# A change to a kernel

A Trainium2 kernel in raw Bass. Each change is traced through the code before it is run; then its result is given, and at the end why.

## The inputs

The reference program's inputs, by name, type and shape:

~~~text
x: float32 [32, 56, 256]
ctx_2048: float32 [32, 1500, 256]
g_xattn: float32 [2]
g_ffn: float32 [2]
L0_xattn_Wq: float32 [256, 256]
L0_xattn_Wg: float32 [256, 256]
L0_xattn_bg: float32 [256]
L0_xattn_Wkv: float32 [512, 256]
L0_xattn_Wo: float32 [256, 256]
L0_ffn_gate_w: float32 [256, 8]
L0_ffn_w_gate_up: float32 [8, 256, 1024]
L0_ffn_w_down: float32 [8, 512, 256]
L0_ffn_shared_gate_up: float32 [256, 1024]
L0_ffn_shared_down: float32 [512, 256]
L1_xattn_wq: float32 [256, 256]
L1_xattn_bq: float32 [256]
L1_xattn_wkv: float32 [512, 256]
L1_xattn_bkv: float32 [512]
L1_xattn_wp: float32 [256, 256]
L1_xattn_bp: float32 [256]
L1_ffn_gate_W_packed: int32 [2048, 128]
L1_ffn_gate_scales: float32 [2048, 8]
L1_ffn_up_W_packed: int32 [2048, 128]
L1_ffn_up_scales: float32 [2048, 8]
L1_ffn_down_W_packed: int32 [256, 1024]
L1_ffn_down_scales: float32 [256, 64]
~~~

## The kernel

This version passes the check below. Parts that the changes do not touch are left out, as marked.

~~~python
from contextlib import ExitStack
import numpy as np
import concourse.bass as bass
from concourse import mybir
F32 = mybir.dt.float32
F32R = mybir.dt.float32r
I32 = mybir.dt.int32
ALU = mybir.AluOpType
ACT = mybir.ActivationFunctionType
AX = mybir.AxisListType
B, L, D, S = 32, 56, 256, 1500
H, HD = 16, 16
P = 128
KC = D // P
HC = P // HD
T = B * L
TT = 2 * L
NT = T // TT
TG = 4 * TT
NG = T // TG
CH = 125
NC = S // CH
CP = 2
NP = NC // CP
CW = D + 4
E, I = 8, 512
IC = I // P
M, MC = 2048, 2048 // P
# ... lines 29 to 34 stand in the diff
class Parts:
    def __init__(self, hi, lo):
        self.hi, self.lo = hi, lo
    def at(self, *index):
        return Parts(self.hi[index], self.lo[index])
def matmul_parts(pe, out, pairs, start=True, stop=True):
    for n, (a, b) in enumerate(pairs):
        passes = ((a.hi, b.lo), (a.hi, b.hi), (a.lo, b.hi))
        for m, (lhs, rhs) in enumerate(passes):
            mm = pe.matmul(out, lhs, rhs, start=(start and n == 0 and m == 0),
                           stop=(stop and n == len(pairs) - 1 and m == 2))
    return mm
class Core:
# ... lines 48 to 54 left out
    def sb(self, name, shape, dt=F32):
        return self.ctx.enter_context(self.nc.sbuf_tensor(name, shape, dt))
    def parts(self, name, shape):
        return Parts(self.sb(name + "_hi", shape, F32R), self.sb(name + "_lo", shape, F32R))
    def ps(self, name, shape):
        return self.ctx.enter_context(self.nc.psum_tensor(name, shape, F32))
    def sem(self, name):
        self.sems.append(self.nc.alloc_semaphore(name=name))
        return self.sems[-1]
# ... lines 64 to 79 left out
def norm_vector(dve, n, x, xn):
# ... lines 81 to 86 left out
    dve.tensor_scalar(n["var"][:, :], n["mv"][:, :, 1], 1e-5, None, ALU.add).then_inc(n["var_done"], 1)
    dve.wait_ge(n["rstd_done"], 1)
    for t in range(NT):
        dve.tensor_scalar(xn[:, t, :], x[:, t, :], n["mv"][:, t, 0:1], n["rstd"][:, t:t + 1],
                          ALU.subtract, ALU.mult).then_inc(n["xn_done"], 1)
# ... lines 92 to 96 left out
def fake_quant(dve, sem, base, src, out, absmax, scale, inverse, n):
# ... lines 98 to 101 left out
    step(dve.tensor_reduce(absmax, src, AX.X, ALU.max, apply_absolute_value=True))
    dve.wait_ge(sem, count[0])
    step(dve.tensor_scalar(scale, absmax, 1.0 / 127.0, 1e-8, ALU.mult, ALU.max))
    dve.wait_ge(sem, count[0])
    step(dve.reciprocal(inverse, scale))
    for first in range(0, n, QG):
        groups = range(first, min(first + QG, n))
        dve.wait_ge(sem, count[0])
        for k in groups:
            step(dve.tensor_scalar(out[:, k, :], src[:, k, :], inverse[:, k:k + 1], MAGIC, ALU.mult, ALU.add))
        dve.wait_ge(sem, count[0])
        for k in groups:
            step(dve.tensor_scalar(out[:, k, :], out[:, k, :], MAGIC, 127.0, ALU.subtract, ALU.min))
        dve.wait_ge(sem, count[0])
        for k in groups:
            step(dve.tensor_scalar(out[:, k, :], out[:, k, :], -127.0, scale[:, k:k + 1], ALU.max, ALU.mult))
# ... lines 118 to 125 left out
def setup(nc, a, K):
    with ExitStack() as ctx:
# ... lines 128 to 134 left out
        banks = [c.ps(f"s_bank{i}", [P, 512]) for i in range(8)]
# ... lines 136 to 138 left out
        full, emptied, quant = c.sem("s_full"), c.sem("s_emptied"), c.sem("s_quant")
        exp_done, min_done, phi_done = c.sem("s_exp"), c.sem("s_min"), c.sem("s_phi")
# ... lines 141 to 148 left out
        split = [m for m in order if isinstance(K["T_" + m], Parts)]
# ... lines 150 to 157 left out
        def _(act):
            with nc.allow_non_contiguous_dma(reason="biases, one value to a partition"):
                for t, v in (("bg", a["L0_xattn_bg"]), ("bq", a["L1_xattn_bq"]),
                             ("bk", a["L1_xattn_bkv"][0:D]), ("bv", a["L1_xattn_bkv"][D:2 * D])):
# ... lines 162 to 168 left out
            for q in range(8):
                act.wait_ge(full, NW + NX + q + 1)
                act.activation(expq[:, q, :], banks[(NW + NX + q) % 8][:, 0:TG], ACT.Exp).then_inc(exp_done, 1)
            for q in range(8):
                k, g = divmod(q, NG)
                act.wait_ge(full, NW + NX + 8 + q + 1)
                act.activation(K["gateT"][:, k, g * TG:(g + 1) * TG], banks[(NW + NX + 8 + q) % 8][:, 0:TG],
                               ACT.Sigmoid, bias=K["bg"][:, k:k + 1]).then_inc(gate_done, 1)
        @block.gpsimd
        def _(pool):
            pool.memset(K["ident"][:, :], 0.0).then_inc(zeroed, 1)
            pool.memset(K["headmask"][:, :], 1.0).then_inc(ones_set, 1)
            pool.memset(K["pairmask"][:, :], 1.0).then_inc(ones_set, 1)
# ... lines 182 to 186 left out
            hm = K["headmask"][:, :].rearrange("p (h n) -> p h n", h=HC)
            pool.affine_select(out=hm, in_=hm, compare_op=ALU.is_ge, fill=0.0, base=0,
                               pattern=[[-HD, HC], [0, L]], channel_multiplier=1).then_inc(masks_set, 1)
            pool.wait_ge(masks_set, 2)
            pool.affine_select(out=hm, in_=hm, compare_op=ALU.is_ge, fill=0.0, base=HD - 1,
                               pattern=[[HD, HC], [0, L]], channel_multiplier=-1).then_inc(masks_set, 1)
            pool.wait_ge(masks_set, 3)
            pool.tensor_copy(K["blockmask"][:, :].rearrange("p (h e) -> p h e", h=HC), hm[:, :, 0:HD]).then_inc(masks_set, 1)
            pm = K["pairmask"][:, :].rearrange("p (j h e) -> p j h e", j=4, h=2)
            pool.affine_select(out=pm[:, :, 0, :], in_=pm[:, :, 0, :], compare_op=ALU.is_ge, fill=0.0, base=L - 1,
                               pattern=[[0, 4], [0, HD]], channel_multiplier=-1).then_inc(masks_set, 1)
            pool.affine_select(out=pm[:, :, 1, :], in_=pm[:, :, 1, :], compare_op=ALU.is_ge, fill=0.0, base=-L,
                               pattern=[[0, 4], [0, HD]], channel_multiplier=1).then_inc(masks_set, 1)
            pool.affine_select(out=K["fold"][:, :], in_=K["fold"][:, :], compare_op=ALU.not_equal, fill=1.0,
                               base=0, pattern=[[-1, L]], channel_multiplier=1).then_inc(masks_set, 1)
            pool.wait_ge(masks_set, 7)
            pool.affine_select(out=K["fold"][:, :], in_=K["fold"][:, :], compare_op=ALU.not_equal, fill=1.0,
                               base=-L, pattern=[[-1, L]], channel_multiplier=1).then_inc(masks_set, 1)
            norm_pool(pool, n)
            for q in range(8):
                pool.wait_ge(exp_done, q + 1)
                pool.tensor_scalar(expq[:, q, :], expq[:, q, :], 1.0, 0.0, ALU.min, ALU.max).then_inc(min_done, 1)
        @block.vector
        def _(dve):
# ... lines 211 to 215 left out
            for i, m in enumerate(order):
                dve.wait_ge(full, i + 1)
                to = K["T_" + m]
                if isinstance(to, Parts):
                    hi, lo = (part[:, :, :].rearrange("p k o -> p (k o)") for part in (to.hi, to.lo))
                    dve.tensor_copy(hi, banks[i % 8][:, :]).then_inc(w_hi, 1)
                    dve.wait_ge(w_hi, split.index(m) + 1)
                    dve.tensor_tensor(lo, banks[i % 8][:, :], hi.bitcast(F32), ALU.subtract).then_inc(emptied, 1)
# ... lines 224 to 229 left out
            for q in range(8):
                k, g = divmod(q, NG)
                dve.wait_ge(min_done, q + 1)
                dve.scalar_tensor_tensor(out=K["phiqT"][:, k, g * TG:(g + 1) * TG], in0=banks[(NW + NX + q) % 8][:, 0:TG],
                                         scalar=0.0, in1=expq[:, q, :], op0=ALU.max, op1=ALU.add).then_inc(phi_done, 1)
# ... lines 235 to 262 left out
def linear_attention(nc, a, K):
    with ExitStack() as ctx:
# ... lines 265 to 282 left out
        gt_bank, s_bank = c.ps("l_gt", [P, 512]), c.ps("l_s", [P, 512])
# ... lines 284 to 288 left out
        k_full, min_done, exp_done, phi_done = c.sem("l_k_full"), c.sem("l_min"), c.sem("l_exp"), c.sem("l_phi")
# ... lines 290 to 310 left out
        def _(pool):
            pool.memset(rows.hi[:, :, D:CW].bitcast(F32), 1.0).then_inc(ones_set, 1)
            pool.memset(rows.lo[:, :, D:CW].bitcast(F32), 0.0).then_inc(ones_set, 1)
            def batch(b, u):
                for g in range(NP):
                    sl = slice(g * CP, (g + 1) * CP)
                    pool.wait_ge(rows_hi, NP * b + g + 1)
                    pool.tensor_tensor(rows.lo[:, sl, 0:D], raw[u][:, sl, :], rows.hi[:, sl, 0:D].bitcast(F32),
                                       ALU.subtract).then_inc(rows_lo, 1)
                    pool.wait_ge(phi_hi, NP * b + g + 1)
                    pool.tensor_tensor(flat(phik.lo[:, sl, :]), phif[:, g % 2, :], flat(phik.hi[:, sl, :]).bitcast(F32),
                                       ALU.subtract).then_inc(phi_lo, 1)
# ... lines 323 to 326 left out
        def _(act):
# ... lines 328 to 331 left out
            def batch(b, n, u, first=False, last=False):
                for g in range(NP):
                    if g + 2 < NP:
                        t_copy(b, g + 2)
                    elif not last:
                        t_copy(b + 1, g + 2 - NP)
                    if g == 4 and not first:
                        act.wait_ge(gt_full, b)
                        act.copy(flat(GT[:, :, :]), gt_bank[:, :]).then_inc(gt_read, 1)
                    act.wait_ge(min_done, NP * b + g + 1)
                    act.activation(expk[:, g % 2, :], expk[:, g % 2, :], ACT.Exp).then_inc(exp_done, 1)
                    if g == 0:
                        act.wait_ge(raw_in[u], 32 * (n + 1))
                    if not first:
                        act.wait_ge(g_part, NP * b - NP + g + 1)
                    act.copy(rows.hi[:, g * CP:(g + 1) * CP, 0:D], raw[u][:, g * CP:(g + 1) * CP, :]).then_inc(rows_hi, 1)
                    act.wait_ge(phi_done, NP * b + g + 1)
                    act.copy(flat(phik.hi[:, g * CP:(g + 1) * CP, :]), phif[:, g % 2, :]).then_inc(phi_hi, 1)
# ... lines 350 to 356 left out
            act.wait_ge(gt_full, B)
            act.copy(flat(GT[:, :, :]), gt_bank[:, :]).then_inc(gt_read, 1)
        @block.vector
        def _(dve):
# ... lines 361 to 364 left out
            def kv_copy(b):
                dve.wait_ge(kv_full, b + 1)
                dve.tensor_tensor(KV[:, :, :], s_bank[:, 0:D].rearrange("p (k e) -> p k e", k=KC),
                                  K["blockmask"][:, :].unsqueeze(1).to_broadcast([P, KC, P]), ALU.mult).then_inc(kv_read, 1)
                for k in range(KC):
                    dve.tensor_scalar(KS[:, k, :], K["blockmask"][:, :], G[:, k, D:D + 1], None, ALU.mult).then_inc(kv_read, 1)
            def nd_use(b):
                dve.wait_ge(nd_full, b + 1)
                dve.tensor_scalar(den[:, :, :], nd[:, :, 1, :], 1e-6, None, ALU.add).then_inc(den_eps, 1)
# ... lines 374 to 376 left out
                dve.tensor_tensor(gden[:, :, :], rden[:, :, :], K["gateT"][:, :, bass.ds(b * L, L)], ALU.mult).then_inc(den_gated, 1)
                dve.wait_ge(den_gated, b + 1)
                dve.tensor_tensor(K["attT"][:, :, bass.ds(b * L, L)], nd[:, :, 0, :], gden[:, :, :], ALU.mult).then_inc(nd_read, 1)
            def t_low(b, g):
                dve.wait_ge(t_hi, NP * b + g + 1)
                cols = slice(g * CP * CH, (g + 1) * CP * CH)
                dve.tensor_tensor(ctxT.lo[:, :, cols], t_bank[g % 2][:, 0:KC * CP * CH].rearrange("p (k n) -> p k n", k=KC),
                                  ctxT.hi[:, :, cols].bitcast(F32), ALU.subtract).then_inc(t_lo, 1)
            def batch(b, first=False, last=False):
                for g in range(NP):
                    if g == 3 and not first:
                        g_copy(b - 1)
                    if g == 5 and not first:
                        kv_copy(b - 1)
                    dve.wait_ge(k_full, NP * b + g + 1)
                    if g >= 2 or not first:
                        dve.wait_ge(phi_done, NP * b + g - 1)
                    dve.tensor_scalar(expk[:, g % 2, :], k_bank[g % 2][0:CH, :], 0.0, None, ALU.min).then_inc(min_done, 1)
                    if g + 2 < NP:
                        t_low(b, g + 2)
                    elif not last:
                        t_low(b + 1, g + 2 - NP)
                    dve.wait_ge(exp_done, NP * b + g + 1)
                    if g >= 2 or not first:
                        dve.wait_ge(phi_lo, NP * b + g - 1)
                    dve.scalar_tensor_tensor(out=phif[:, g % 2, :], in0=k_bank[g % 2][0:CH, :], scalar=0.0,
                                             in1=expk[:, g % 2, :], op0=ALU.max, op1=ALU.add).then_inc(phi_done, 1)
                if not first:
                    nd_use(b - 1)
# ... lines 406 to 415 left out
        def _(pe):
# ... lines 417 to 473 left out
            def batch(b, n, u, first=False, last=False, known=False):
                for g in range(NP):
                    k_group(b, g, first)
                    if g + 2 < NP:
                        t_group(b, 0, u, g + 2)
                    elif not last:
                        t_group(b + 1, n, 1 - u, g + 2 - NP)
                    if g == 5 and not first:
                        numden(b - 1)
                    if g >= 3:
                        g_group(b, g - 3, first)
                    elif not first:
                        g_group(b - 1, g + 3, False)
                    if g == 3 and not first:
                        gt(b - 1)
                    if g == 4 and not first:
                        kv(b - 1, not known)
# ... lines 491 to 504 left out
def experts(nc, a, K):
    with ExitStack() as ctx:
# ... lines 507 to 528 left out
        o_full, o_read, small = c.sem("e_o_full"), c.sem("e_o_read"), c.sem("e_small")
        t_full, t_read, r_full = c.sem("e_t_full"), c.sem("e_t_read"), c.sem("e_r_full")
        exp_go, exp_done, iota_done, rank_done = c.sem("e_exp_go"), c.sem("e_exp"), c.sem("e_iota"), c.sem("e_rank")
# ... lines 532 to 553 left out
        def _(pool):
# ... lines 555 to 558 left out
            pool.tensor_copy(ranks[:, :, :], irank[:, :].unsqueeze(1).to_broadcast([TT, NT, E])).then_inc(rank_done, 1)
            norm_pool(pool, n)
            pool.wait_ge(wr_hi, 1)
            pool.tensor_tensor(wr.lo[:, :, :], wr_in_full[:, :, :], wr.hi[:, :, :].bitcast(F32), ALU.subtract).then_inc(wr_done, 1)
            def split(m, u, part):
                pool.wait_ge(w_hi, W_PARTS * m + part + 1)
                to = w_target(u, part)
                pool.tensor_tensor(full(to.lo), w_source(part), full(to.hi).bitcast(F32), ALU.subtract).then_inc(w_done, 1)
            def expert(m, u, last=False):
                for g in range(STEPS):
                    for j in range(IC):
                        k = (m * STEPS + g) * IC + j
                        pool.wait_ge(h_hi, k + 1)
                        pool.tensor_tensor(hT[g % 2].lo[:, j, :], h[:, j % 2, :], hT[g % 2].hi[:, j, :].bitcast(F32),
                                           ALU.subtract).then_inc(h_lo, 1)
# ... lines 574 to 584 left out
        def _(act):
            def split(m, u, part, known):
# ... lines 587 to 590 left out
                act.copy(full(w_target(u, part).hi), w_source(part)).then_inc(w_hi, 1)
            act.wait_ge(wr_in, 16)
            act.copy(wr.hi[:, :, :], wr_in_full[:, :, :]).then_inc(wr_hi, 1)
# ... lines 594 to 600 left out
            act.activation(pr[:, :, :], key[:, :, :], ACT.Exp).then_inc(exp_done, 1)
# ... lines 602 to 607 left out
            def high(m, g, j, known):
# ... lines 609 to 611 left out
                act.copy(hT[g % 2].hi[:, j, :], h[:, j % 2, :]).then_inc(h_hi, 1)
            def expert(m, u, known=False, last=False):
                for g in range(STEPS):
                    for j in range(IC):
# ... lines 616 to 622 left out
                        if g == 1 and j < W_PARTS and not last:
                            split(m + 1, 1 - u, j, known)
            expert(0, 0, known=True)
            with act.Fori(0, E // 2 - 1) as i:
# ... lines 627 to 629 left out
            expert(E, 0, last=True)
            high(E, STEPS - 1, IC - 1, False)
        @block.vector
        def _(dve):
            step = in_order(dve, small)
            for t in range(NT):
                dve.wait_ge(o_full, t + 1)
                dve.scalar_tensor_tensor(out=K["x"][:, t, :], in0=d_bank[t % 4][0:TT, 0:D], scalar=K["gate_tanh"][:, 0:1],
                                         in1=K["x"][:, t, :], op0=ALU.mult, op1=ALU.add).then_inc(o_read, 1)
            dve.wait_ge(o_read, NT)
            norm_vector(dve, n, K["x"], xn)
            for g in range(NT // 2):
                dve.wait_ge(t_hi, g + 1)
                cols = slice(g * 2 * TT, (g + 1) * 2 * TT)
                dve.tensor_tensor(xnT.lo[:, :, cols], g_bank[g % 2][:, 0:TG].rearrange("p (k n) -> p k n", k=KC),
                                  xnT.hi[:, :, cols].bitcast(F32), ALU.subtract).then_inc(t_read, 1)
            dve.wait_ge(r_full, 1)
            logits = d_bank[0][0:TT, 0:NT * E].rearrange("p (t e) -> p t e", e=E)
            wide = lambda v: v.unsqueeze(2).to_broadcast([TT, NT, E])
            step(dve.tensor_reduce(mx[:, :], logits, AX.X, ALU.max))
            dve.tensor_tensor(key[:, :, :], logits, wide(mx[:, :]), ALU.subtract).then_inc(exp_go, 1)
            dve.wait_ge(exp_done, 1)
            step(dve.tensor_reduce(tot[:, :], pr[:, :, :], AX.X, ALU.add))
            step(dve.reciprocal(tot[:, :], tot[:, :]))
            step(dve.tensor_tensor(pr[:, :, :], pr[:, :, :], wide(tot[:, :]), ALU.mult))
# ... lines 655 to 658 left out
            for r in range(2):
                step(dve.tensor_reduce(mx[:, :], rest[:, :, :], AX.X, ALU.max))
                step(dve.tensor_tensor(key[:, :, :], rest[:, :, :], wide(mx[:, :]), ALU.is_equal))
                step(dve.tensor_tensor(key[:, :, :], key[:, :, :], ranks[:, :, :], ALU.mult))
                step(dve.tensor_reduce(mx[:, :], key[:, :, :], AX.X, ALU.max))
                step(dve.tensor_tensor(pick[:, :, :], key[:, :, :], wide(mx[:, :]), ALU.is_equal))
                if r == 0:
                    step(dve.tensor_copy(chosen, pick[:, :, :]))
                    step(dve.scalar_tensor_tensor(out=rest[:, :, :].rearrange("p t e -> p (t e)"),
                                                  in0=pick[:, :, :].rearrange("p t e -> p (t e)"), scalar=-2.0,
                                                  in1=rest[:, :, :].rearrange("p t e -> p (t e)"), op0=ALU.mult, op1=ALU.add))
                else:
                    step(dve.tensor_tensor(chosen, chosen, pick[:, :, :], ALU.add))
            step(dve.tensor_tensor(pr[:, :, :], pr[:, :, :], chosen, ALU.mult))
            step(dve.tensor_reduce(tot[:, :], pr[:, :, :], AX.X, ALU.add))
            step(dve.reciprocal(tot[:, :], tot[:, :]))
            step(dve.tensor_tensor(chosen, pr[:, :, :], wide(tot[:, :]), ALU.mult))
            def up(m, g, known):
                for j in range(IC):
# ... lines 678 to 682 left out
                    dve.tensor_tensor(h[:, j % 2, :], sil[:, j % 2, :], u_bank[j % 2][:, 0:TG], ALU.mult).then_inc(h_full, 1)
            def down(m, g, known):
# ... lines 685 to 687 left out
                for q in range(4):
                    t = 4 * g + q
                    dve.scalar_tensor_tensor(out=acc[:, t, :], in0=d_bank[q][0:TT, 0:D], scalar=comb[:, t, bass.ds(m, 1)],
                                             in1=acc[:, t, :], op0=ALU.mult, op1=ALU.add).then_inc(d_read, 1)
# ... lines 692 to 698 left out
            def result(g):
                dve.wait_ge(d_read, 4 * (E * STEPS + g + 1))
                of = lambda t: t[:, 4 * g:4 * g + 4, :].rearrange("p t d -> p (t d)")
                dve.scalar_tensor_tensor(out=of(K["x"]), in0=of(acc), scalar=K["gate_tanh"][:, 2:3], in1=of(K["x"]),
                                         op0=ALU.mult, op1=ALU.add)
            expert(0, True)
            with dve.Fori(1, E) as m:
# ... lines 706 to 716 left out
        def _(pe):
            for t in range(NT):
                if t >= 4:
                    pe.wait_ge(o_read, t - 3)
                for i in range(KC):
                    mm = pe.matmul(d_bank[t % 4][0:TT, 0:D], K["attT"][:, i, t * TT:(t + 1) * TT], K["T_Wo"][:, i, :],
                                   start=(i == 0), stop=(i == KC - 1))
                mm.then_inc(o_full, 1)
# ... lines 725 to 765 left out
            with pe.Fori(0, E // 2) as i:
# ... lines 767 to 769 left out
A_PLAN = [line.split() for line in (
    "S P0 K10 E D P1 K11 P2 K12",
    "S X E P0 V0 P1 P2",
    "S P0 V1 E D P1 V2 P2 V3",
    "S V4 E V5 X P0 P1 +T0 F +T1 P2",
    "S P0 +K00 E D P1 +T2 P2 +T3",
    "S X E P0 +K01 P1 P2",
    "S P0 +T4 P1 +T5 E D P2",
    "S X E P0 +K02 P1 F P2")]
A_AHEAD = [w[1:] for slot in A_PLAN for w in slot if w[0] == "+"]
A_ORDER = A_AHEAD + [w for slot in A_PLAN for w in slot if w[0] in "TKV"]
Q4 = 4
KG = 3
GW = S // KG
def queries(nc, a, K):
    with ExitStack() as ctx:
        c = Core(nc, ctx)
        xn = c.sb("q_xn", [TT, NT, D])
        xnT = c.sb("q_xnT", [P, KC, T])
        am, sc, iv = (c.sb(f"q_{m}", [TT, NT]) for m in ("am", "sc", "iv"))
        t_bank = [c.ps(f"q_t{i}", [P, 512]) for i in range(4)]
# ... lines 791 to 797 stand in the diff
            norm_pool(pool, n)
        @block.vector
        def _(dve):
            norm_vector(dve, n, K["x"], xn)
            dve.wait_ge(n["xn_done"], NT)
# ... lines 803 to 808 stand in the diff
                         t_bank[g % 4][:, 0:TG].rearrange("p (k n) -> p k n", k=KC)).then_inc(t_read, 1)
            for q in range(KC * NG):
# ... lines 811 to 817 stand in the diff
                pe.wait_ge(small, quantised(2 * g + 1))
                if g >= 4:
                    pe.wait_ge(t_read, g - 3)
                transpose_tiles(pe, t_bank[g % 4], xn, g, K["ident"]).then_inc(t_full, 1)
            pe.wait_ge(t_read, NT // 2)
            for q in range(KC * NG):
                k, g = divmod(q, NG)
                if q >= 4:
                    pe.wait_ge(q_read, q - 3)
                for i in range(KC):
# ... lines 828 to 830 left out
def softmax_attention(nc, a, K):
    with ExitStack() as ctx:
        c = Core(nc, ctx)
        ctx_sb = c.sb("a_ctx", [CH, NC, D])
        ctxT = c.parts("a_ctxT", [P, KC, S])
        keyT = c.parts("a_keyT", [P, KC, S])
        val = c.sb("a_val", [CH, NC, Q4, 2, 64], F32R)
        wk, wv = K["T_wk"], K["T_wv"]
        qfull = c.sb("a_qfull", [P, KC, HC, L])
        qbd = c.parts("a_qbd", [P, KC, HC, L])
        prob = [c.sb(f"a_prob{u}", [TT, S]) for u in range(2)]
        probT = c.parts("a_probT", [CH, NC, 2 * TT])
        mxs = c.sb("a_mxs", [TT, PAIRS])
# ... lines 844 to 855 stand in the diff
        o_bank = c.ps("a_o", [P, 512])
        ctx_in = c.sem("a_ctx_in")
        q_masked, q_hi, q_made = c.sem("a_q_masked"), c.sem("a_q_hi"), c.sem("a_q_made")
        a_full = [c.sem(f"a_a_full{i}") for i in range(2)]
        a_hi = [c.sem(f"a_a_hi{i}") for i in range(2)]
        a_read = [c.sem(f"a_a_read{i}") for i in range(2)]
        s_full, max_done, exp_done = c.sem("a_s_full"), c.sem("a_max"), c.sem("a_exp")
        p_full = [c.sem(f"a_p_full{i}") for i in range(2)]
# ... lines 864 to 870 stand in the diff
        o_at, l_at, f_at = slice(0, 4 * L), slice(256, 256 + L), slice(320, 320 + L)
        block = ctx.enter_context(nc.Block())
        AN = len(A_ORDER) // 2
        flat = lambda t: t.rearrange("p c d -> p (c d)")
        def load(sp, b):
            v = a["ctx_2048"][bass.ds(b, 1), :, :].rearrange("b (p c) d -> p (b c) d", p=CH)
            sp.dma_start(ctx_sb[0:112, :, :], v[0:112, :, :]).then_inc(ctx_in, 16)
            sp.dma_start(ctx_sb[112:CH, :, :], v[112:CH, :, :]).then_inc(ctx_in, 16)
        @block.sync
        def _(sp):
            load(sp, 0)
            last_t = A_ORDER.index("T5")
            with sp.Fori(0, B - 1) as b:
                sp.wait_ge(a_full[last_t % 2], AN * b + last_t // 2 + 1)
                load(sp, b + 1)
        @block.gpsimd
        def _(pool):
            pool.memset(half[:, :], 0.0).then_inc(half_zero, 1)
            hm = K["headmask"][:, :].rearrange("p (h n) -> p h n", h=HC)
# ... lines 890 to 912 stand in the diff
                if w[0] == "+":
                    if not last:
                        out.append((w[1], w[1:], b + 1))
                elif w[0] in "TKVESD":
                    out.append((w[0], w, b))
                elif w[0] == "P" and (j or not first):
                    out.append(("P", w, b if j else b - 1))
                elif w[0] == "X" and (j > 1 or not first):
                    out.append(("X", w, b if j > 1 else b - 1))
# ... lines 922 to 934 left out
        def targets(w):
            g = int(w[-1])
            if w[0] == "T":
                return [t[:, :, g * CP * CH:(g + 1) * CP * CH] for t in (ctxT.hi, ctxT.lo)]
            if w[0] == "K":
                return [t[:, int(w[1]), g * GW:(g + 1) * GW] for t in (keyT.hi, keyT.lo)]
            return [val[:, g * CP:(g + 1) * CP, :, part, :] for part in range(2)]
        def source(w):
# ... lines 943 to 945 left out
            if w[0] == "K":
                return bank[:, 0:GW]
            return bank[0:CH, :].rearrange("p (c q e) -> p c q e", c=CP, q=4)
        @block.scalar
        def _(act):
            def piece(b, w):
                i, nth = place(w)
                act.wait_ge(a_full[i], AN * b + nth)
                if w[0] == "K":
                    k = int(w[1])
                    act.activation(targets(w)[0], source(w), ACT.Identity, bias=K["bk"][:, k:k + 1]).then_inc(a_hi[i], 1)
                else:
                    act.copy(targets(w)[0], source(w)).then_inc(a_hi[i], 1)
# ... lines 959 to 973 stand in the diff
                        piece(of, w)
            for w in A_AHEAD:
                piece(0, w)
            for j in range(PAIRS):
                slot(0, j, first=True)
            with act.Fori(1, B - 1) as b:
                for j in range(PAIRS):
                    slot(b, j)
            for j in range(PAIRS):
# ... lines 983 to 988 stand in the diff
                i, nth = place(w)
                hi, lo = targets(w)
                dve.wait_ge(a_hi[i], AN * b + nth)
                if w[0] == "K":
                    k = int(w[1])
                    dve.scalar_tensor_tensor(out=lo, in0=source(w), scalar=K["bk"][:, k:k + 1], in1=hi.bitcast(F32),
                                             op0=ALU.add, op1=ALU.subtract).then_inc(a_read[i], 1)
                else:
# ... lines 997 to 1005 stand in the diff
                dve.tensor_tensor(p_target(probT.lo, j, f), p_source(i), p_target(probT.hi, j, f).bitcast(F32),
                                  ALU.subtract).then_inc(p_read[i], 1)
# ... lines 1008 to 1032 stand in the diff
                    select(b - 1, 1)
                if j == 4:
                    if not first:
                        outputs(b - 1, 1)
                    select(b, 0)
                if j >= 4:
                    pick(b, (j - 4) // 2)
                elif not first:
                    pick(b - 1, (j + 4) // 2)
            def slot(b, j, first=False, last=False):
                for kind, w, of in steps(b, j, first, last):
# ... lines 1044 to 1047 left out
                    elif kind == "P":
                        p_low(of, (j - 1) % PAIRS, int(w[1]))
# ... lines 1050 to 1054 left out
            for j in range(PAIRS):
                slot(0, j, first=True)
            with dve.Fori(1, B - 1) as b:
                for j in range(PAIRS):
                    slot(b, j)
            for j in range(PAIRS):
                slot(B - 1, j, last=True)
            outputs(B - 1, 0)
            select(B - 1, 1)
            pick(B - 1, 2)
            for f in range(3):
# ... lines 1066 to 1071 stand in the diff
            def wait_pieces(b, pieces):
                for i in range(2):
                    nth = [place(w)[1] for w in pieces if place(w)[0] == i]
                    if nth:
                        pe.wait_ge(a_read[i], AN * b + max(nth))
            def piece(b, w, known=False):
                i, nth = place(w)
                bank = a_bank[i]
                if not known or nth > 1:
                    pe.wait_ge(a_read[i], AN * b + nth - 1)
# ... lines 1082 to 1089 left out
                elif w[0] == "K":
# ... lines 1091 to 1093 left out
                    mm = matmul_parts(pe, bank[:, 0:GW],
                                      [(wk.at(slice(None), i, slice(k * P, (k + 1) * P)),
                                        ctxT.at(slice(None), i, slice(g * GW, (g + 1) * GW))) for i in range(KC)])
# ... lines 1097 to 1103 left out
            def scores(b, j, known):
                k, q = divmod(j, 4)
                if q == 0:
                    pe.wait_ge(q_made, KC * b + k + 1)
                    wait_pieces(b, [f"K{k}{g}" for g in range(KG)])
                if not known or PAIRS * b + j:
                    pe.wait_ge(exp_done, PAIRS * b + j)
                pair = qbd.at(slice(None), k, slice(2 * q, 2 * q + 2), slice(None))
                pair = Parts(pair.hi.rearrange("p h n -> p (h n)"), pair.lo.rearrange("p h n -> p (h n)"))
                for g in range(KG):
                    mm = matmul_parts(pe, s_bank[0:TT, g, 0:GW], [(pair, keyT.at(slice(None), k, slice(g * GW, (g + 1) * GW)))])
                mm.then_inc(s_full, 1)
            def turn(b, j, f, known):
                if f == 0:
                    pe.wait_ge(exp_done, PAIRS * b + j + 1)
                i, nth = p_place(j, f)
                if not known or 12 * b + nth > 1:
                    pe.wait_ge(p_read[i], 12 * b + nth - 1)
# ... lines 1122 to 1126 left out
            def values(b, q, known):
                for i in range(2):
                    pe.wait_ge(p_read[i], 12 * b + 3 * (q + 1))
                if not known or 4 * b + q:
                    pe.wait_ge(pick_done, 4 * b + q)
                for ch in range(NC):
# ... lines 1133 to 1136 left out
                    for p in (probT.lo, probT.hi):
                        mm = pe.matmul(o_bank[:, o_at], val[:, ch, q, :, :].rearrange("p s e -> p (s e)"), p[:, ch, :],
                                       start=(ch == 0 and p is probT.lo), stop=(ch == NC - 1 and p is probT.hi))
                mm.then_inc(v_full, 1)
            def fold(b, k, known):
                pe.wait_ge(sum_done, 4 * b + 2 * k + 2)
                pe.wait_ge(lsel_done, 2 * b + k + 1)
                if not known or 2 * b + k:
                    pe.wait_ge(o_done, 2 * b + k)
                for q in range(2):
                    pe.matmul(o_bank[:, f_at], half[:, 64 * (1 - q):64 * (1 - q) + P], osum[:, q, :], start=(q == 0), stop=(q == 1))
                pe.matmul(o_bank[:, l_at], lsel[:, :, :, :].rearrange("p j h e -> p (j h e)"), K["fold"][:, :],
                          start=True, stop=True).then_inc(o_full, 1)
            def slot(b, j, first=False, last=False):
                for kind, w, of in steps(b, j, first, last):
                    if kind == "S":
                        scores(b, j, first)
                    elif kind == "P":
                        turn(of, (j - 1) % PAIRS, int(w[1]), first)
                    elif kind == "X":
# ... lines 1157 to 1163 left out
            for j in range(PAIRS):
                slot(0, j, first=True)
            with pe.Fori(1, B - 1) as b:
                for j in range(PAIRS):
                    slot(b, j)
            for j in range(PAIRS):
                slot(B - 1, j, last=True)
            for f in range(3):
                turn(B - 1, PAIRS - 1, f, False)
            values(B - 1, 3, False)
            fold(B - 1, 1, False)
def attention_output(nc, a, K):
    with ExitStack() as ctx:
# ... lines 1177 to 1183 left out
        small, r_full, r_read, t_full, t_read, q_full, q_read = (
            c.sem(f"p_{m}") for m in ("small", "r_full", "r_read", "t_full", "t_read", "q_full", "q_read"))
        block = ctx.enter_context(nc.Block())
        @block.gpsimd
        def _(pool):
            pool.tensor_tensor(gated_bias[:, :], K["bp"][:, :], K["gate_tanh"][:, 1:2].to_broadcast([TT, D]), ALU.mult).then_inc(bias_gated, 1)
            pool.wait_ge(bias_gated, 1)
            pool.tensor_tensor(K["x"][:, :, :], K["x"][:, :, :], gated_bias[:, :].unsqueeze(1).to_broadcast([TT, NT, D]),
                               ALU.add).then_inc(bias_added, 1)
        @block.scalar
        def _(act):
            for t in range(NT):
                act.wait_ge(r_full, t + 1)
                act.copy(o[:, t, :], q_bank[t % 4][0:TT, 0:D]).then_inc(r_read, 1)
            for g in range(NT // 2):
                act.wait_ge(t_full, g + 1)
                act.copy(oT[:, :, g * 2 * TT:(g + 1) * 2 * TT],
                         t_bank[g % 4][:, 0:TG].rearrange("p (k n) -> p k n", k=KC)).then_inc(t_read, 1)
        @block.vector
        def _(dve):
# ... lines 1204 to 1206 left out
            for t in range(NT):
                dve.wait_ge(q_full, t + 1)
                dve.scalar_tensor_tensor(out=K["x"][:, t, :], in0=q_bank[t % 4][0:TT, 0:D], scalar=K["gate_tanh"][:, 1:2],
                                         in1=K["x"][:, t, :], op0=ALU.mult, op1=ALU.add).then_inc(q_read, 1)
        @block.tensor
        def _(pe):
            for t in range(NT):
                if t >= 4:
                    pe.wait_ge(r_read, t - 3)
                for k in range(KC):
                    mm = pe.transpose(q_bank[t % 4][0:TT, k * P:(k + 1) * P], K["attT"][:, k, t * TT:(t + 1) * TT], K["ident"][:, :])
# ... lines 1218 to 1223 left out
            for t in range(NT):
# ... lines 1225 to 1227 left out
                else:
                    pe.wait_ge(q_read, t - 3)
# ... lines 1230 to 1233 left out
def dequantise(nc, a, K):
    with ExitStack() as ctx:
# ... lines 1236 to 1275 left out
        def _(dve):
            step = in_order(dve, small)
            flat = lambda t: t[:, :, :].rearrange("p k e -> p (k e)")
            def low(n):
                for f in range(4):
                    dve.wait_ge(hi_done, 4 * n + f + 1)
                    hi, lo, bank = target(n, f)
                    dve.tensor_tensor(lo, bank, hi.bitcast(F32), ALU.subtract).then_inc(emptied, 1)
# ... lines 1284 to 1298 left out
        def _(pool):
            flat = lambda t: t[:, :, :].rearrange("p k e -> p (k e)")
            pool.memset(turning[:, :], 7.5).then_inc(turning_set, 1)
            for n in range(len(jobs)):
                u = n % 2
                pool.wait_ge(signed, n + 1)
                pool.tensor_tensor(flat(v1[u]).rearrange("p (s k) -> p s k", k=BLK), flat(v1[u]).rearrange("p (s k) -> p s k", k=BLK),
                                   scl[u][:, :].unsqueeze(2).to_broadcast([P, 64, BLK]), ALU.mult).then_inc(factor, 1)
                pool.wait_ge(factor, n + 1)
                pool.wait_ge(small, NS * (n + 1))
                pool.tensor_tensor(flat(v0[u]), flat(v0[u]), flat(v1[u]), ALU.mult).then_inc(scaled, 1)
        @block.scalar
        def _(act):
            def sign(n):
# ... lines 1313 to 1316 left out
                act.activation(v1[u][:, :, :], nib[u][:, :, :], ACT.Sign, scale=-1.0, bias=turning[:, :]).then_inc(signed, 1)
            act.wait_ge(turning_set, 1)
            sign(0)
            for n in range(len(jobs)):
                if n + 1 < len(jobs):
                    sign(n + 1)
                for f in range(4):
                    act.wait_ge(turned, 4 * n + f + 1)
                    hi, _, bank = target(n, f)
                    act.copy(hi, bank).then_inc(hi_done, 1)
# ... lines 1327 to 1343 left out
def feed_forward(nc, a, out, K):
    with ExitStack() as ctx:
# ... lines 1346 to 1360 left out
        def _(pool):
            norm_pool(pool, n)
            def low(s, u):
                pool.wait_ge(h_hi, s + 1)
                pool.tensor_tensor(hT[u].lo[:, :], h[:, u, :], hT[u].hi[:, :].bitcast(F32), ALU.subtract).then_inc(h_lo, 1)
# ... lines 1366 to 1369 left out
        def _(act):
# ... lines 1371 to 1374 left out
            def square(s, u, first):
# ... lines 1376 to 1378 left out
                act.activation(sq[:, u, :], g_bank[u][:, 0:TG], ACT.Square, scale=0.044715 ** 0.5).then_inc(sq_done, 1)
            def tanh(s, u, first):
# ... lines 1381 to 1383 left out
                act.activation(tn[:, u, :], sq[:, u, :], ACT.Tanh, scale=0.7978845608028654).then_inc(tanh_done, 1)
            def high(s, u, first):
# ... lines 1386 to 1388 left out
                act.copy(hT[u].hi[:, :], h[:, u, :]).then_inc(h_hi, 1)
# ... lines 1390 to 1401 left out
        def _(dve):
            norm_vector(dve, n, K["x"], xn)
            for g in range(NT // 2):
                dve.wait_ge(t_hi, g + 1)
                cols = slice(g * 2 * TT, (g + 1) * 2 * TT)
                dve.tensor_tensor(xnT.lo[:, :, cols], g_bank[g % 2][:, 0:TG].rearrange("p (k n) -> p k n", k=KC),
                                  xnT.hi[:, :, cols].bitcast(F32), ALU.subtract).then_inc(t_read, 1)
            def inner(s, u):
                dve.wait_ge(sq_done, s + 1)
                dve.scalar_tensor_tensor(out=sq[:, u, :], in0=sq[:, u, :], scalar=1.0, in1=g_bank[u][:, 0:TG],
                                         op0=ALU.add, op1=ALU.mult).then_inc(inner_done, 1)
            def product(s, u, first):
                dve.wait_ge(tanh_done, s + 1)
                dve.scalar_tensor_tensor(out=h1[:, u, :], in0=tn[:, u, :], scalar=1.0, in1=g_bank[u][:, 0:TG],
                                         op0=ALU.add, op1=ALU.mult).then_inc(gelu_done, 1)
# ... lines 1417 to 1420 left out
                dve.scalar_tensor_tensor(out=h[:, u, :], in0=h1[:, u, :], scalar=0.5, in1=u_bank[u][:, 0:TG],
                                         op0=ALU.mult, op1=ALU.mult).then_inc(h_full, 1)
            def result(g):
                dve.wait_ge(d_full, MC * (g + 1))
                for q in range(4):
                    xq = K["x"][:, bass.ds(4 * g + q, 1), :].rearrange("p t d -> p (t d)")
                    dve.scalar_tensor_tensor(out=xq, in0=d_bank[q][0:TT, 0:D], scalar=K["gate_tanh"][:, 3:4],
                                             in1=xq, op0=ALU.mult, op1=ALU.add).then_inc(x_done, 1)
# ... lines 1429 to 1483 left out
def build(nc, a, out):
    with ExitStack() as ctx:
        c = Core(nc, ctx)
        K = {
            "x": c.sb("x", [TT, NT, D]), "attT": c.sb("attT", [P, KC, T]),
            "ident": c.sb("ident", [P, P]), "headmask": c.sb("headmask", [P, TG]), "blockmask": c.sb("blockmask", [P, P]),
            "pairmask": c.sb("pairmask", [TT, P]), "fold": c.sb("fold", [TT, L]),
            "gates": c.sb("gates", [TT, 5]), "gate_tanh": c.sb("gate_tanh", [TT, 4]), "bp": c.sb("bp", [TT, D]),
        }
# ... lines 1493 to 1499 left out
        with ExitStack() as until_attention:
# ... lines 1501 to 1510 left out
            K["qT"] = until_attention.enter_context(nc.sbuf_tensor("qT", [P, KC, T], F32))
# ... lines 1512 to 1538 left out
~~~

## The check

Each version is built for the chip and then run in the instruction-level simulator with its race detector on. The run must end, and the outputs must be finite and agree with the reference within bounds. A version can fail by a data race, a semaphore race, a deadlock, NaN or inf, wrong values, a read of memory that it has not written, or a refusal by the build. The simulator fills memory that was never written with NaN and refuses most reads of bytes that still belong to an earlier tile. The race detector takes semaphore waits and drains, with what follows from them, as order. Queue order serves between TensorE's matmuls and transposes, except in the row-tile case below; on another engine it does not order a compute instruction's write after an earlier compute instruction's read, whatever the distance. It also counts as data races, when nothing orders them, two engines on one PSUM bank and 32-partition quadrant, reads included; two matmuls from different row tiles of one tiling mode into one bank and quadrant; and two Pool instructions in which different Q7 cores both read or both write the same 16 partitions, the cores being counted from each operand's start partition. A wait on an engine's compute instruction covers its earlier compute instructions. Most reads of SBUF or PSUM bytes last written under another tensor's name are refused, padding included.

## Change 1, to the kernel above

~~~diff
--- before.py
+++ after.py
@@ -29,6 +29,7 @@
 BLK = 32
 MAGIC = 12582912.0
 PAIRS = H // 2
+SCALE = HD ** -0.5
 QG = 4
 def full(t):
     return t[tuple(slice(None) for _ in t.shape)]
@@ -791,7 +792,7 @@
         q_bank = [c.ps(f"q_q{i}", [P, 512]) for i in range(4)]
         n = norm_buffers(c, "n2")
         small, t_full, t_read, q_full, q_read = (c.sem(f"q_{m}") for m in ("small", "t_full", "t_read", "q_full", "q_read"))
-        STEPS_ALL = 3 + 3 * NT
+        bq_scaled, bq_done = c.sb("q_bq_scaled", [P, KC]), c.sem("q_bq_done")
         block = ctx.enter_context(nc.Block())
         @block.gpsimd
         def _(pool):
@@ -803,6 +804,8 @@
             fake_quant(dve, small, 0, xn[:, :, :], xn, am[:, :], sc[:, :], iv[:, :], NT)
         @block.scalar
         def _(act):
+            act.mul(bq_scaled[:, :], K["bq"][:, :], SCALE).then_inc(bq_done, 1)
+            act.wait_ge(bq_done, 1)
             for g in range(NT // 2):
                 act.wait_ge(t_full, g + 1)
                 act.copy(xnT[:, :, g * 2 * TT:(g + 1) * 2 * TT],
@@ -811,7 +814,7 @@
                 k, g = divmod(q, NG)
                 act.wait_ge(q_full, q + 1)
                 act.activation(K["qT"][:, k, g * TG:(g + 1) * TG], q_bank[q % 4][:, 0:TG], ACT.Identity,
-                               bias=K["bq"][:, k:k + 1]).then_inc(q_read, 1)
+                               bias=bq_scaled[:, k:k + 1], scale=SCALE).then_inc(q_read, 1)
         @block.tensor
         def _(pe):
             for g in range(NT // 2):
@@ -844,12 +847,13 @@
         lsum = c.sb("a_lsum", [TT, PAIRS])
         linv = c.sb("a_linv", [TT, PAIRS])
         lsel = c.sb("a_lsel", [TT, 4, 2, HD])
-        lT, ratio, biased = c.sb("a_lT", [P, L]), c.sb("a_ratio", [P, L]), c.sem("a_biased")
+        lT = c.sb("a_lT", [P, L])
         mask64 = c.sb("a_mask64", [P, 4, L])
         half = c.sb("a_half", [P, 3 * 64])
         picked = c.sb("a_picked", [P, 4, L])
+        two = c.sb("a_two", [P, 2, L])
         osum = c.sb("a_osum", [P, 2, L])
-        mraw = c.sb("a_mraw", [TT, PAIRS])
+        two_done = c.sem("a_two_done")
         s_bank = c.ps("a_s", [P, 3, 512])
         a_bank = [c.ps(f"a_a{i}", [P, 512]) for i in range(2)]
         p_bank = [c.ps(f"a_p{i}", [P, 512]) for i in range(2)]
@@ -864,7 +868,6 @@
         p_hi = [c.sem(f"a_p_hi{i}") for i in range(2)]
         p_read = [c.sem(f"a_p_read{i}") for i in range(2)]
         linv_done, lsel_done = c.sem("a_linv_done"), c.sem("a_lsel_done")
-        mraw_done = c.sem("a_mraw_done")
         v_full, pick_done, sum_done = c.sem("a_v_full"), c.sem("a_pick_done"), c.sem("a_sum_done")
         o_full, lt_done, o_done = c.sem("a_o_full"), c.sem("a_lt_done"), c.sem("a_o_done")
         half_zero, masks_set = c.sem("a_half_zero"), c.sem("a_masks_set")
@@ -890,23 +893,55 @@
             pool.tensor_tensor(mask64[:, :, :], hm[:, 0:4, :], hm[:, 4:8, :], ALU.add).then_inc(masks_set, 1)
             pool.wait_ge(half_zero, 1)
             pool.tensor_tensor(half[:, 64:128], K["ident"][:, 0:64], K["ident"][:, 64:128], ALU.add).then_inc(masks_set, 1)
-            def spread(b, known):
+            def spread(b, k, known=False):
                 mask = K["headmask"][:, :].rearrange("p (h n) -> p h n", h=HC)
-                for k in range(KC):
-                    nth = KC * b + k + 1
-                    q = K["qT"][:, k, bass.ds(b * L, L)]
-                    pool.tensor_tensor(qfull[:, k, :, :], mask, q.unsqueeze(1).to_broadcast([P, HC, L]), ALU.mult).then_inc(q_masked, 1)
-                    pool.wait_ge(q_masked, nth)
-                    if not known:
-                        pool.wait_ge(s_full, PAIRS * b - PAIRS + 4 * k + 4)
-                    pool.tensor_tensor(qbd.hi[:, k, :, :], qfull[:, k, :, :], mask, ALU.mult).then_inc(q_hi, 1)
-                    pool.wait_ge(q_hi, nth)
-                    pool.tensor_tensor(qbd.lo[:, k, :, :], qfull[:, k, :, :], qbd.hi[:, k, :, :].bitcast(F32),
-                                       ALU.subtract).then_inc(q_made, 1)
-                    pool.wait_ge(q_made, nth)
-            spread(0, True)
-            with pool.Fori(1, B) as b:
-                spread(b, False)
+                nth = KC * b + k + 1
+                q = K["qT"][:, k, bass.ds(b * L, L)]
+                pool.tensor_tensor(qfull[:, k, :, :], mask, q.unsqueeze(1).to_broadcast([P, HC, L]), ALU.mult).then_inc(q_masked, 1)
+                pool.wait_ge(q_masked, nth)
+                if not known:
+                    pool.wait_ge(s_full, PAIRS * b - PAIRS + 4 * k + 4)
+                pool.tensor_tensor(qbd.hi[:, k, :, :], qfull[:, k, :, :], mask, ALU.mult).then_inc(q_hi, 1)
+                pool.wait_ge(q_hi, nth)
+                pool.tensor_tensor(qbd.lo[:, k, :, :], qfull[:, k, :, :], qbd.hi[:, k, :, :].bitcast(F32),
+                                   ALU.subtract).then_inc(q_made, 1)
+                pool.wait_ge(q_made, nth)
+            def select(b, k, known=False):
+                pool.wait_ge(linv_done, 2 * b + k + 1)
+                if not known:
+                    pool.wait_ge(o_full, 2 * b + k)
+                pool.tensor_tensor(lsel[:, :, :, :], K["pairmask"][:, :].rearrange("p (j h e) -> p j h e", j=4, h=2),
+                                   linv[:, 4 * k:4 * k + 4].unsqueeze(2).unsqueeze(3).to_broadcast([TT, 4, 2, HD]),
+                                   ALU.mult).then_inc(lsel_done, 1)
+            def head_sum(b, q, known):
+                nth = 4 * b + q + 1
+                pool.wait_ge(pick_done, nth)
+                pool.tensor_tensor(two[:, :, :], picked[:, 0:2, :], picked[:, 2:4, :], ALU.add).then_inc(two_done, 1)
+                pool.wait_ge(two_done, nth)
+                if q % 2 == 0 and (not known or q):
+                    pool.wait_ge(o_full, 2 * b + q // 2)
+                pool.tensor_tensor(osum[:, q % 2, :], two[:, 0, :], two[:, 1, :], ALU.add).then_inc(sum_done, 1)
+            def batch(b, first=False, last=False):
+                if not first:
+                    select(b - 1, 1)
+                    head_sum(b - 1, 2, False)
+                    head_sum(b - 1, 3, False)
+                if not last:
+                    spread(b + 1, 0)
+                select(b, 0, first)
+                head_sum(b, 0, first)
+                head_sum(b, 1, first)
+                if not last:
+                    spread(b + 1, 1)
+            spread(0, 0, known=True)
+            spread(0, 1, known=True)
+            batch(0, first=True)
+            with pool.Fori(1, B - 1) as b:
+                batch(b)
+            batch(B - 1, last=True)
+            select(B - 1, 1)
+            head_sum(B - 1, 2, False)
+            head_sum(B - 1, 3, False)
         def steps(b, j, first, last):
             out = []
             for w in A_PLAN[j]:
@@ -959,15 +994,20 @@
             def exp(b, j):
                 act.wait_ge(max_done, PAIRS * b + j + 1)
                 act.activation(prob[j % 2][:, :].rearrange("p (g n) -> p g n", g=KG), s_bank[0:TT, :, 0:GW], ACT.Exp,
-                               bias=mxs[:, j:j + 1], scale=HD ** -0.5, accum_out=lsum[:, j:j + 1]).then_inc(exp_done, 1)
+                               bias=mxs[:, j:j + 1], accum_out=lsum[:, j:j + 1]).then_inc(exp_done, 1)
             def p_high(b, j, f):
                 i, nth = p_place(j, f)
                 act.wait_ge(p_full[i], 12 * b + nth)
                 act.copy(p_target(probT.hi, j, f), p_source(i)).then_inc(p_hi[i], 1)
+            def sums(b, k):
+                act.wait_ge(o_full, 2 * b + k + 1)
+                act.copy(lT[:, :], o_bank[:, l_at]).then_inc(lt_done, 1)
             def slot(b, j, first=False, last=False):
                 for kind, w, of in steps(b, j, first, last):
                     if kind == "E":
                         exp(b, j)
+                        if j in (0, 4) and not first:
+                            sums(b - 1, j // 4)
                     elif kind == "P":
                         p_high(of, (j - 1) % PAIRS, int(w[1]))
                     elif kind in "TKV":
@@ -983,6 +1023,10 @@
                 slot(B - 1, j, last=True)
             for f in range(3):
                 p_high(B - 1, PAIRS - 1, f)
+            sums(B - 1, 0)
+            sums(B - 1, 1)
+            act.wait_ge(o_done, 2 * B)
+            act.activation(K["attT"][:, 1, :], K["attT"][:, 1, :], ACT.Identity, bias=K["bv"][:, 1:2])
         @block.vector
         def _(dve):
             def piece(b, w):
@@ -997,9 +1041,7 @@
                     dve.tensor_tensor(lo, source(w), hi.bitcast(F32), ALU.subtract).then_inc(a_read[i], 1)
             def maximum(b, j):
                 dve.wait_ge(s_full, PAIRS * b + j + 1)
-                dve.tensor_reduce(mraw[:, j:j + 1], s_bank[0:TT, :, 0:GW], AX.XY, ALU.max, negate=True).then_inc(mraw_done, 1)
-                dve.wait_ge(mraw_done, PAIRS * b + j + 1)
-                dve.tensor_scalar(mxs[:, j:j + 1], mraw[:, j:j + 1], HD ** -0.5, None, ALU.mult).then_inc(max_done, 1)
+                dve.tensor_reduce(mxs[:, j:j + 1], s_bank[0:TT, :, 0:GW], AX.XY, ALU.max, negate=True).then_inc(max_done, 1)
             def p_low(b, j, f):
                 i, nth = p_place(j, f)
                 dve.wait_ge(p_hi[i], 12 * b + nth)
@@ -1008,25 +1050,17 @@
             def select(b, k):
                 dve.wait_ge(exp_done, PAIRS * b + 4 * k + 4)
                 dve.reciprocal(linv[:, 4 * k:4 * k + 4], lsum[:, 4 * k:4 * k + 4]).then_inc(linv_done, 1)
-                dve.wait_ge(linv_done, 2 * b + k + 1)
-                dve.tensor_tensor(lsel[:, :, :, :], K["pairmask"][:, :].rearrange("p (j h e) -> p j h e", j=4, h=2),
-                                  linv[:, 4 * k:4 * k + 4].unsqueeze(2).unsqueeze(3).to_broadcast([TT, 4, 2, HD]),
-                                  ALU.mult).then_inc(lsel_done, 1)
             def pick(b, q):
                 nth = 4 * b + q + 1
                 dve.wait_ge(v_full, nth)
+                if not isinstance(b, int) or nth > 1:
+                    dve.wait_ge(sum_done, nth - 1)
                 dve.tensor_tensor(picked[:, :, :].rearrange("p h n -> p (h n)"), o_bank[:, o_at],
                                   mask64[:, :, :].rearrange("p h n -> p (h n)"), ALU.mult).then_inc(pick_done, 1)
-                dve.wait_ge(pick_done, nth)
-                dve.tensor_reduce(osum[:, q % 2, :], picked[:, :, :].rearrange("p h n -> p n h"), AX.X, ALU.add).then_inc(sum_done, 1)
             def outputs(b, k):
                 nth = 2 * b + k + 1
-                dve.wait_ge(o_full, nth)
-                dve.tensor_copy(lT[:, :], o_bank[:, l_at]).then_inc(lt_done, 1)
                 dve.wait_ge(lt_done, nth)
-                dve.tensor_tensor(ratio[:, :], o_bank[:, f_at], lT[:, :], ALU.mult).then_inc(o_done, 1)
-                dve.wait_ge(o_done, nth)
-                dve.tensor_scalar(K["attT"][:, k, bass.ds(b * L, L)], ratio[:, :], K["bv"][:, k:k + 1], None, ALU.add).then_inc(biased, 1)
+                dve.tensor_tensor(K["attT"][:, k, bass.ds(b * L, L)], o_bank[:, f_at], lT[:, :], ALU.mult).then_inc(o_done, 1)
             def finish(b, j, first):
                 if j == 0 and not first:
                     outputs(b - 1, 0)
@@ -1066,6 +1100,8 @@
                 p_low(B - 1, PAIRS - 1, f)
             pick(B - 1, 3)
             outputs(B - 1, 1)
+            dve.wait_ge(o_done, 2 * B)
+            dve.tensor_scalar(K["attT"][:, 0, :], K["attT"][:, 0, :], K["bv"][:, 0:1], None, ALU.add)
         @block.tensor
         def _(pe):
             pe.wait_ge(masks_set, 2)
~~~

### Trace

1. The diff in order.
 - `SCALE = HD ** -0.5` = 0.25 is added.
 - `queries`: `STEPS_ALL` goes. New `q_bq_scaled` [128, 2] and `q_bq_done`. ACT scales the bias, then writes `qT` with `scale=SCALE`.
 - `softmax_attention` buffers: `ratio`, `biased`, `mraw` and `mraw_done` go. `two` [128, 2, 56] and `two_done` come.
 - Pool: `spread` is split by k and interleaved with `select` (writes `lsel`) and `head_sum` (writes `two`, `osum`).
 - ACT: `exp` loses its scale. `sums` copies `o_bank[:, l_at]` to `lT`. The tail gains two `sums` and a bias on `attT[:, 1, :]`.
 - DVE: `maximum` writes `mxs` directly, `select` keeps only the reciprocal, `pick` waits on `sum_done`, and `outputs` waits on `lt_done` and writes `attT`. The tail gains a bias on `attT[:, 0, :]`.

2. `queries`. The result is 0.25·psum + 0.25·bq = 0.25·(psum + bq), so scores arrive scaled and `-max` matches `exp` without a scale. `bq_scaled` is written before its read, with `act.wait_ge(bq_done, 1)` between. ACT accepts a [P, 1] bias. No printed line uses `STEPS_ALL`; lines 828 to 830 are left out. Values agree here.

3. `maximum` and `exp`. Could `mxs[:, j]` be overwritten before the previous batch's `exp` reads it? `maximum(b, j)` waits `s_full` 8b+j+1, and `scores(b, j)` waits `exp_done` 8b+j, which covers `exp(b-1, j)`. ACT reads `s_bank` after `max_done`, so the two engines do not share those banks at once. Closed.

4. Pool `spread`. Counts run (0,0)=1, (0,1)=2, (1,0)=3, (1,1)=4. `spread(b+1, k)` waits `s_full` ≥ 8b+4k+4, the last scores of batch b that read `qbd` at that k. PE `scores(b+1, 0)` needs `q_made` 2b+3, from the middle of Pool's batch b, and `scores(b+1, 4)` needs 2b+4, from its end. For `qfull`, reuse follows `wait_ge(q_made, nth)`. Ordered.

5. Pool `select` and `head_sum`.
 - `lsel` is rewritten after `o_full` ≥ 2b+k, so after the previous fold.
 - DVE rewrites `linv[:, 0:4]` at `select(b, 0)`. Pool's earlier read leads to `lsel_done`, fold(b-1, 0), `o_full`, `lt_done`, then `outputs(b-1, 0)`, which DVE runs earlier in batch b.
 - `two` is rewritten only after `pick_done` nth, and that `pick` waited `sum_done` nth-1, so the old read is over.
 - `osum[:, 0]` waits `o_full` 2b or 2b+1; `osum[:, 1]` comes after that wait on Pool.
 All these orders come from semaphores.

6. `o_bank`, now read by ACT as well. From A_PLAN, `D` stands in slots 0, 2, 4 and 6; the printed `j` tests (0, 4, `(j - 4) // 2`) fit `finish` running there, though the call line is left out.
 - Steady batch b, slot 0: ACT runs `exp(b, 0)`, then `sums(b-1, 0)` on `o_full` 2b-1. DVE runs `outputs(b-1, 0)` on `lt_done` 2b-1, then `pick(b-1, 2)`. PE's `values(b-1, 3)` waits `pick_done` 4b-1, so it is behind both readers.
 - At slot 4 `sums(b-1, 1)` waits `o_full` 2b. DVE's next reads follow `lt_done` 2b, and `values(b, 1)` waits `pick_done` 4b+1.
 No bank conflict shows.
 - `lT` is rewritten only after a fold that waited `o_done` of the previous output.

7. Does slot 0 progress in steady state? The plan is `S P0 K10 E D P1 K11 P2 K12`. ACT does P0, K10, `exp`, `sums`, then P1 and P2. DVE does the maximum, P0, K10 and D, then P1 and P2. `sums` comes before P1 and P2 on ACT, so DVE's wait in D depends only on things ahead of P1. It progresses.

8. The tail, B = 32, b = 31. Does it keep that order? On ACT, after the last slots:
 `for f in range(3): p_high(B - 1, PAIRS - 1, f)`, then `sums(B - 1, 0)`, `sums(B - 1, 1)`.
 On DVE: `outputs(B - 1, 0)`, `select(B - 1, 1)`, `pick(B - 1, 2)`, then the three `p_low(B - 1, PAIRS - 1, f)`, then `pick(B - 1, 3)` and `outputs(B - 1, 1)`.
 On PE: `turn(B - 1, PAIRS - 1, f)` for three f, `values(B - 1, 3)`, `fold(B - 1, 1)`.
 So `sums` now stands after all three pieces on ACT, while DVE's wait stands before all three.

9. Values of `lt_done`. In slots of batch b, ACT runs `sums(b - 1, 0)` and `sums(b - 1, 1)` for b = 1 to 31, which gives 62. `outputs(31, 0)` has nth = 2·31+0+1 = 63. The 63rd increment can come only from the tail's `sums(31, 0)`, behind `p_high(31, 7, 2)`.

10. Can ACT reach it without DVE? `p_high(31, 7, f)` waits `p_full[i]` ≥ 372+nth, from PE's `turn`, and `turn` waits `p_read[i]` ≥ 372+nth-1. `p_place` is left out, but there are two `p_bank` tensors and two `p_read` semaphores, so among three pieces two share a bank. Pieces alternating gives 24 a batch, 12 per bank, which agrees with `12 * b` and with `values` waiting 3(q+1). Pieces 21, 22 and 23 then get (i=1, nth 11), (i=0, nth 12), (i=1, nth 12).
 `turn(31, 7, 2)` waits `p_read[1]` ≥ 372+11 = 383, which needs `p_low(31, 7, 0)`. Under any other placement on two banks, the later of the shared pair still needs the earlier one's `p_low`.

11. The cycle closes. DVE stands at `dve.wait_ge(lt_done, 63)` and `p_low(31, 7, 0)` is behind it. PE waits on that `p_low` for the third turn. ACT waits for that turn's `p_full` in `p_high(31, 7, 2)`, and the only source of `lt_done` 63 is behind that. Pool waits for `linv_done` 64 behind the same DVE wait. Nothing outside this circle increments `lt_done` or `p_read`. Before the change, `outputs` waited `o_full` and copied `lT` on DVE itself, so DVE's tail did not depend on ACT's tail.

12. Other places. The final bias passes wait `o_done` 64 and touch separate halves of `attT`; both are legal operands, but neither is reached. Pool's new operands are all in SBUF.

13. Weighing. No earlier race, wrong value or unwritten read is found in the printed lines. The tail's circular wait holds on every schedule, since each queue executes its waits in program order and the counts are fixed. The forecast is that the version hangs at the end of `softmax_attention`.

Verdict before the run: it deadlocks (chance of passing: 4 in 100).

### Result

The version deadlocked.

~~~text
DeadlockException: Deadlock detected!
simulate(): machine quiescent with 19 timeline(s) still parked — deadlock:
  core 0 I-6124: parked on SemWait { wait: SyncWait { sync_type: semaphore, id: 120, ant_name: Some("a_linv_done"), wait_mode: sem_ge_imm, wait_value: Some(64), wait_reg: None }, receive_overhead_ns: 8 }
  core 0 I-6533: parked on SemWait { wait: SyncWait { sync_type: semaphore, id: 115, ant_name: Some("a_p_full1"), wait_mode: sem_ge_imm, wait_value: Some(384), wait_reg: None }, receive_overhead_ns: 8 }
  core 0 I-7004: parked on SemWait { wait: SyncWait { sync_type: semaphore, id: 126, ant_name: Some("a_lt_done"), wait_mode: sem_ge_imm, wait_value: Some(63), wait_reg: None }, receive_overhead_ns: 7 }
  core 0 I-8582: parked on SemWait { wait: SyncWait { sync_type: semaphore, id: 119, ant_name: Some("a_p_read1"), wait_mode: sem_ge_imm, wait_value: Some(383), wait_reg: None }, receive_overhead_ns: 29 }
[cut]
~~~

## Trying a fix

Steps 8 to 11 found this. a_lt_done 63 is DVE, a_p_full1 384 ACT, a_p_read1 383 PE and a_linv_done 64 Pool; the other parked timelines are cut. ACT must raise lt_done 63 before its tail p_high calls, so only sums(B - 1, 0) moves ahead.

~~~diff
--- before.py
+++ after.py
@@ -1022,7 +1022,7 @@
             for j in range(PAIRS):
                 slot(B - 1, j, last=True)
+            sums(B - 1, 0)
             for f in range(3):
                 p_high(B - 1, PAIRS - 1, f)
-            sums(B - 1, 0)
             sums(B - 1, 1)
             act.wait_ge(o_done, 2 * B)
~~~

The moved copy waits o_full 63, raised by fold(31, 0), which A_PLAN puts in slot 7, before the tail turns. DVE then passes outputs and reaches its p_low calls. sums(B - 1, 1) still waits o_full 64 and stays last. On o_bank, values(31, 3) waits pick_done 127, behind lt_done 63. No count or space changes. The main risk is a race or wrong value that the hang hid. Chance of passing: 88 in 100.

The patched version passed the check.

The pass confirms that the circle is gone and that no hidden fault of the change fails the check; the patched version was not run on a chip. The patch cures the fault and gives up no part of the change. The cause's "before its tail p_high calls" asks too much: only the third call, `p_high(31, 7, 2)`, waits on a turn that needs DVE's tail `p_low`. No other printed place needs mending.

## Why change 1 failed

The rule that decides the case comes from the code: each queue passes its waits in program order, so an increment must not stand behind work that needs the waiting engine's later instructions. A chip would hang as well; the Trainium skill's page on debugging hangs names an unsatisfiable set of semaphore waits as a usual cause. In the passing kernel `outputs` waited for `o_full` and copied `lT` on DVE itself.

The trace in hindsight. The forecast was right. Steps 8 to 11 decided it, by setting ACT's tail order against DVE's and counting `lt_done` to 62. Step 10 inferred `p_place`, which is left out; the message's `a_p_full1` 384 and `a_p_read1` 383 agree with the alternation it assumed. The last sentence of step 11 says too much: before the change DVE's tail did depend on ACT's tail, since `p_low` waits for `p_hi` from the tail's `p_high`. What did not depend on it was `outputs(B - 1, 0)`, so there was no circle. Step 6 inferred the left-out call of `finish`. The patched version carries the same Pool, `o_bank` and `bq_scaled` code, so its pass settles for the checker that those accesses, closed in steps 2 to 7, hold there.

To carry over. When a step of a software pipeline moves to another engine, compare the order of the peeled tail on both engines with the order inside the slots, and count the semaphore to its last value: the producer must not stand behind work that needs the waiting engine's later instructions.
